# A change to a kernel

A Trainium2 kernel in raw Bass. Each change is traced through the code before it is run; then its result is given, and at the end why.

## The inputs

From the reference program:

~~~python
kernel_name = 'mk_sandwich_d1_jaxref_r8_1a6905'
_drawn_inputs = setup_inputs
def setup_inputs(seed: int=0):
    np.random.seed(seed)
    _w = jnp.asarray
    def _L0_attn_setup():
        import jax, jax.numpy as jnp
        import numpy as np
        B, N, D = (2, 256, 128)
        H, DH = (16, 64)
        key = jax.random.key(seed)
        ks = jax.random.split(key, 5)
        s = 0.02
        return {'x': jax.random.normal(ks[0], (B, N, D), dtype=jnp.float32), 'W_w': jax.random.normal(ks[1], (3 * H * DH, D), dtype=jnp.float32) * s, 'W_b': jax.random.normal(ks[2], (3 * H * DH,), dtype=jnp.float32) * s, 'out_w': jax.random.normal(ks[3], (D, H * DH), dtype=jnp.float32) * s, 'out_b': jax.random.normal(ks[4], (D,), dtype=jnp.float32) * s}
    _L0_attn_in = _L0_attn_setup()
    def _L0_ffn_setup():
        import jax, jax.numpy as jnp
        import numpy as np
        from jax import lax
        T, B, I, M, O = (32, 64, 128, 128, 128)
        def _xavier(key, shape):
            fan_out, fan_in = shape
            limit = float(np.sqrt(6.0 / (fan_in + fan_out)))
            return jax.random.uniform(key, shape, jnp.float32, -limit, limit)
        key = jax.random.key(seed)
        ks = jax.random.split(key, 9)
        x = jax.random.normal(ks[0], (T, B, I), jnp.float32)
        return {'x': x, 'wf': _xavier(ks[1], (M, I)), 'uf': _xavier(ks[2], (M, M)), 'bf': jnp.zeros((M,), jnp.float32), 'wi': _xavier(ks[3], (M, I)), 'ui': _xavier(ks[4], (M, M)), 'bi': jnp.zeros((M,), jnp.float32), 'wc': _xavier(ks[5], (M, I)), 'uc': _xavier(ks[6], (M, M)), 'bc': jnp.zeros((M,), jnp.float32), 'wo': _xavier(ks[7], (O, I)), 'uo': _xavier(ks[8], (O, M)), 'bo': jnp.zeros((O,), jnp.float32), 'in_c': jnp.zeros((M,), jnp.float32)}
    _L0_ffn_in = _L0_ffn_setup()
    _d = {'L0_attn_x': _L0_attn_in['x'], 'L0_attn_W_w': _L0_attn_in['W_w'], 'L0_attn_W_b': _L0_attn_in['W_b'], 'L0_attn_out_w': _L0_attn_in['out_w'], 'L0_attn_out_b': _L0_attn_in['out_b'], 'L0_ffn_wf': _L0_ffn_in['wf'], 'L0_ffn_uf': _L0_ffn_in['uf'], 'L0_ffn_bf': _L0_ffn_in['bf'], 'L0_ffn_wi': _L0_ffn_in['wi'], 'L0_ffn_ui': _L0_ffn_in['ui'], 'L0_ffn_bi': _L0_ffn_in['bi'], 'L0_ffn_wc': _L0_ffn_in['wc'], 'L0_ffn_uc': _L0_ffn_in['uc'], 'L0_ffn_bc': _L0_ffn_in['bc'], 'L0_ffn_wo': _L0_ffn_in['wo'], 'L0_ffn_uo': _L0_ffn_in['uo'], 'L0_ffn_bo': _L0_ffn_in['bo'], 'L0_ffn_in_c': _L0_ffn_in['in_c']}
    _x0 = _d['L0_attn_x']
    _d['L0_attn_x'] = jax.random.normal(jax.random.fold_in(jax.random.key(seed), 1), (1, 2048, 128), dtype=_x0.dtype)
    del _x0
    return _d
def setup_inputs(seed=0):
    import zlib
    import numpy as np
    out = dict(_drawn_inputs(seed))
    spreads = {'L0_ffn_bf': (0.0, 2.0),
     'L0_ffn_bi': (0.0, 0.8),
     'L0_ffn_bc': (0.0, 0.451),
     'L0_ffn_bo': (0.0, 0.1),
     'L0_ffn_in_c': (0.0, 0.1)}
    factors = {'L0_ffn_wf': 14.426, 'L0_ffn_uf': 64.0, 'L0_ffn_ui': 8.0, 'L0_ffn_uc': 2.999}
    for name, (base, spread) in spreads.items():
        noise = np.random.default_rng([zlib.crc32(name.encode()), seed]).standard_normal(out[name].shape)
        drawn = base * np.exp(spread * noise) if base else spread * noise
        out[name] = jnp.asarray(drawn.astype(out[name].dtype))
    for name, factor in factors.items():
        out[name] = (out[name] * factor).astype(out[name].dtype)
    return out
~~~

## The kernel

This version passes the check below. Parts that the changes do not touch are left out, as marked.

~~~python
from contextlib import ExitStack
import concourse.bass as bass
from concourse import mybir
F32 = mybir.dt.float32
F32R = mybir.dt.float32r
ACT = mybir.ActivationFunctionType
ALU = mybir.AluOpType
AX = mybir.AxisListType
P = 128
DH = 64
CH = 512
EPS = 1e-5
class Plan:
    def __init__(self, tokens, heads):
        self.tokens = tokens
        self.tiles = tokens // P
        self.qblk = 1024
        self.blocks = tokens // self.qblk
        self.chunks = tokens // CH
        self.pairs = heads // 2
        self.head_steps = self.blocks * self.tiles
        self.steps = 2 * self.head_steps
        assert self.blocks == 2 and self.tiles == 16 and self.chunks == 4
    def units(self, last):
        by = [[] for _ in range(self.steps)]
        half = self.tiles // 2 * self.chunks
        def spread(units, first, count):
            for i, u in enumerate(units):
                by[first + i * count // len(units)].append(u)
        for e in range(2):
            s = e * self.head_steps
            spread([("max", e, 1, i) for i in range(half)], s, 12)
            by[s + 12].append(("max_row", e, 1))
            if e == 0:
                by[s + 12].append(("out", 0))
                by[s + 12].append(("out", 1))
                by[s + 13].append(("out", 2))
                by[s + 14].append(("out", 3))
            elif not last:
                for g in range(4):
                    by[s + 13 + g].append(("value", g))
            if e == 0 or not last:
                spread([("max", 1 - e, 0, i) for i in range(half)], s + 13, 15)
                by[s + 28].append(("max_row", 1 - e, 0))
            if e == 0 and not last:
                for i in range(8):
                    by[s + 22 + i].append(("project", i // 4, i % 4))
        return by
def first_in(units, kind, *args):
    flat = [u for step in units for u in step]
    return next(i for i, u in enumerate(flat) if u[:1 + len(args)] == (kind,) + args)
def last_in(units, kind, *args):
    flat = [u for step in units for u in step]
    return max(i for i, u in enumerate(flat) if u[:1 + len(args)] == (kind,) + args)
def bass_attention_then_gated_step(nc, x, w_pair, w_out, w_ffn, vecs, ident_in, y):
    plan = Plan(x.shape[0], 2 * w_pair.shape[0])
    N, T, QB, PAIRS = plan.tokens, plan.tiles, plan.qblk, plan.pairs
    S, HS = plan.steps, plan.head_steps
    SCALE = float(DH) ** -0.5
    units, units_last = plan.units(False), plan.units(True)
    U = sum(len(s) for s in units)
    HALF = T // 2 * plan.chunks
    U0 = 4 + 8 + 4 + HALF + 1
    WQ, WK, WV, BV, BQ, BK = 0, P, 2 * P, 3 * P, 4 * P, 4 * P + 1
    assert U % 2 == 0 and (U0 + U) % 2 == U0 % 2
    NSTAT = 6
    with ExitStack() as ctx:
        def sb(name, shape, dt=F32):
            return ctx.enter_context(nc.sbuf_tensor(name, shape, dt))
        def sem(name):
            return ctx.enter_context(nc.semaphore(name))
# ... lines 72 to 76 left out
        own = [slice(0, DH), slice(DH, P)]
        other = [slice(DH, P), slice(0, DH)]
        max_row_at = [DH, 0]
        values_hi = [sb(f"values_hi{e}", [P, T, 2 * DH], F32R) for e in range(2)]
        values_lo = [sb(f"values_lo{e}", [P, T, DH + 1], F32R) for e in range(2)]
        values_full = sb("values_full", [P, T, P])
# ... lines 83 to 85 left out
        numer = sb("numer", [P, QB])
        recip = sb("recip", [P, QB])
        sums = sb("sums", [P, QB // P])
        recips = sb("recips", [P, QB // P])
        heads_out = sb("heads_out", [P, N])
# ... lines 91 to 115 left out
        CONST, OUT, TURN, ZT, GATE, HID, YT = 0, 1, 5, 9, 13, 25, 29
        ps = ctx.enter_context(nc.psum_tensor("ps", [P, 8, CH], F32))
        AUX, PV = 6, 4
        def aux(k):
            return ps[:, AUX + k % 2, :]
        def bank(v):
            return ps[:, v % 8, :]
# ... lines 123 to 125 left out
        max_in = [sem("max0_in"), sem("max1_in")]
        zeroed, consts_set = sem("zeroed"), sem("consts_set")
        xn_ready = sem("xn_ready")
        aux_full, aux_free = sem("aux_full"), sem("aux_free")
        scores_ready = sem("scores_ready")
        probs_ready, hi_ready, lo_ready = sem("probs_ready"), sem("hi_ready"), sem("lo_ready")
        pv_done = sem("pv_done")
        numer_ready = sem("numer_ready")
        sums_in, recips_ready = sem("sums_in"), sem("recips_ready")
        recip_row_in, recip_in = sem("recip_row_in"), sem("recip_in")
        heads_ready = sem("heads_ready")
        stage_hi = sem("stage_hi")
        v_hi, v_lo = sem("v_hi"), sem("v_lo")
# ... lines 139 to 149 left out
        MEMSETS = 10
        def st(n):
            b = 2 * (n % 2)
            return ps[:, b:b + 2, :]
        block = ctx.enter_context(nc.Block())
        @block.sync
        def _(sp):
            def assemble(e):
                for dst, rows, part in ((keys_full, own, 0), (keys_full, other, 1), (keys_hi, own, 0),
                                        (queries_hi, own, 2), (queries_hi, other, 2), (queries_lo, own, 3)):
                    sp.dma_start(dst[e][rows[e], :].bitcast(F32),
                                 staged[own[e], part, :].bitcast(F32)).then_inc(head_in[e], 16)
            def row_in(e, b, u):
                sp.wait_ge(aux_free, u + 1)
                r = max_row_at[e]
                sp.dma_start(queries_lo[e][r:r + 1, b * QB:(b + 1) * QB].bitcast(F32)
                             .rearrange("a (t q) -> a t q", q=P),
                             minus_max[:, :].bitcast(F32)).then_inc(max_in[e], 16)
            def spread_recips(block):
                sp.wait_ge(numer_ready, block + 2)
                sp.dma_start(sums[:, :], numer[DH:DH + 1, :].rearrange("a (p c) -> a p c", p=P)).then_inc(sums_in, 16)
                sp.wait_ge(recips_ready, block + 2)
                sp.dma_start(recip[DH:DH + 1, :].rearrange("a (p c) -> a p c", p=P), recips[:, :]).then_inc(recip_row_in, 16)
                sp.wait_ge(recip_row_in, block * 16 + 32)
                sp.dma_start(recip[0:DH, :], recip[DH:DH + 1, :].unsqueeze(1).to_broadcast([1, DH, QB])).then_inc(recip_in, 16)
            sp.dma_start(x_sb, x.rearrange("(t p) d -> p t d", p=P)).then_inc(x_in, 16)
            sp.dma_start(ident[:, :], ident_in).then_inc(const_in, 16)
            sp.dma_start(wp[:, :], w_pair[0]).then_inc(wp_in, 16)
            sp.dma_start(wo[:, :], w_out[0:P, :]).then_inc(wo_in, 16)
            sp.dma_start(vec[:, :], vecs).then_inc(const_in, 16)
            sp.wait_ge(aux_free, 4 + 8)
            sp.wait_ge(consts_set, MEMSETS)
            assemble(0)
            row_in(0, 0, U0 - 1)
            def pair(p, units, last):
                base = p * U + U0
                if not last:
                    sp.wait_ge(aux_full, base)
                    sp.dma_start(wp[:, :], w_pair[bass.ds(p + 1, 1)].rearrange("a p n -> (a p) n")
                                 ).then_inc(wp_in, 16)
                sp.wait_ge(scores_ready, p * S + 1)
                assemble(1)
                spread_recips(p * 4 - 1)
                row_in(0, 1, base + first_in(units, "max_row", 0, 1))
                sp.wait_ge(aux_full, base + last_in(units, "out") + 1)
                sp.dma_start(wo[:, :], w_out[bass.ds(p * P, P), :]).then_inc(wo_in, 16)
                spread_recips(p * 4)
                row_in(1, 0, base + first_in(units, "max_row", 1, 0))
                if not last:
                    sp.wait_ge(aux_full, base + first_in(units, "max", 1, 1) + 2)
                    assemble(0)
                spread_recips(p * 4 + 1)
                row_in(1, 1, base + first_in(units, "max_row", 1, 1))
                spread_recips(p * 4 + 2)
                if not last:
                    row_in(0, 0, base + first_in(units, "max_row", 0, 0))
            with sp.Fori(0, PAIRS - 1) as p:
                pair(p, units, False)
            pair(PAIRS - 1, units_last, True)
            spread_recips(PAIRS * 4 - 1)
            sp.wait_ge(head_in[0], 96 * PAIRS)
            sp.wait_ge(head_in[1], 96 * PAIRS)
            sp.dma_start(ffn, w_ffn).then_inc(const_in, 16)
            sp.dma_start(x_sb, x.rearrange("(t p) d -> p t d", p=P)).then_inc(x_in, 16)
            for c in range(4):
                sp.wait_ge(y_ready, c + 1)
# ... lines 216 to 219 left out
        def _(pool):
            for e in range(2):
                nc.gpsimd.memset(keys_hi[e][:, :].bitcast(F32), 0.0).then_inc(zeroed, 1)
                nc.gpsimd.memset(queries_lo[e][:, :].bitcast(F32), 0.0).then_inc(consts_set, 1)
                nc.gpsimd.memset(values_hi[e][:, :, DH:2 * DH].bitcast(F32), 1.0).then_inc(consts_set, 1)
                nc.gpsimd.memset(values_lo[e][:, :, DH:DH + 1].bitcast(F32), 0.0).then_inc(consts_set, 1)
            nc.gpsimd.memset(attn[:, :], 0.0).then_inc(consts_set, 1)
            nc.gpsimd.memset(probs[:, :, :], 0.0).then_inc(pv_done, PV0)
            nc.gpsimd.memset(numer[0:DH, :], 0.0).then_inc(consts_set, 1)
            nc.gpsimd.memset(heads_out[:, :], 0.0).then_inc(heads_ready, 1)
        @block.scalar
        def _(act):
            act.wait_ge(ln_mom, 1)
            act.wait_ge(eps_set, 1)
            nc.scalar.activation(std[:, :], moments[:, :, 1], ACT.Sqrt, bias=eps[:, 0:1]).then_inc(ln_std, 1)
            def exp_step(g, n):
                first = isinstance(g, int) and g < 2
                act.wait_ge(scores_ready, g + 1)
                if first:
                    act.wait_ge(pv_done, PV0)
                else:
                    act.wait_ge(lo_ready, g - 1)
                nc.scalar.activation(probs[:, n % 2, :].rearrange("p (b c) -> p b c", c=CH), st(n),
                                     ACT.Exp, scale=SCALE).then_inc(probs_ready, 1)
                act.wait_ge(probs_ready, g + 1)
                if not first:
                    act.wait_ge(pv_done, PV0 + g - 3)
                nc.scalar.copy(probs_hi[:, n % 4, :], probs[:, n % 2, :]).then_inc(hi_ready, 1)
            def value_hi(e):
                nc.scalar.copy(values_hi[e][:, :, 0:DH], values_full[:, :, e * DH:(e + 1) * DH]).then_inc(v_hi, 1)
            act.wait_ge(aux_free, 16)
            act.wait_ge(consts_set, MEMSETS)
            value_hi(0)
            exp_step(0, 0)
            exp_step(1, 1)
            def pair(p, units, last):
                for n in range(S):
                    g = p * S + n
                    if n == 2:
                        act.wait_ge(pv_done, PV0 + p * S)
                        value_hi(1)
                    if n == HS + 20 and not last:
                        act.wait_ge(aux_free, p * U + U0 + last_in(units, "value") + 1)
                        act.wait_ge(pv_done, PV0 + p * S + HS)
                        value_hi(0)
                    if not (last and n + 2 >= S):
                        exp_step(g + 2, n + 2)
                    if n % T == T - 1:
                        act.wait_ge(pv_done, PV0 + g + 1)
                        act.wait_ge(heads_ready, p * 4 + n // T + 2)
                        nc.scalar.copy(numer[0:DH + 1, :].rearrange("p (b c) -> p b c", c=CH),
                                       ps[0:DH + 1, PV:PV + 2, :]).then_inc(numer_ready, 1)
            with act.Fori(0, PAIRS - 1) as p:
                pair(p, units, False)
            pair(PAIRS - 1, units_last, True)
            def std_of(k):
                act.wait_ge(ln_mom, 2 + k)
                nc.scalar.activation(std[:, 4 * (k % 4):4 * (k % 4) + 4], moments[:, 4 * (k % 4):4 * (k % 4) + 4, 1],
                                     ACT.Sqrt, bias=eps[:, 0:1]).then_inc(ln_std, 1)
# ... lines 279 to 296 left out
        def _(ve):
            nc.vector.memset(eps[:, :], EPS).then_inc(eps_set, 1)
            nc.vector.memset(numer[DH:DH + 1, :], 1.0).then_inc(numer_ready, 1)
            ve.wait_ge(x_in, 16)
            for t in range(T):
                nc.vector.bn_stats(stats[:, t, :], x_sb[:, t, :]).then_inc(ln_stat, 1)
            ve.wait_ge(ln_stat, T)
            for t in range(T):
                ins = nc.vector.bn_aggr(moments[:, t, :], stats[:, t, :])
            ins.then_inc(ln_mom, 1)
            ve.wait_ge(ln_std, 1)
            nc.vector.reciprocal(rstd[:, :], std[:, :]).then_inc(ln_rstd, 1)
            ve.wait_ge(ln_rstd, 1)
            for t in range(T):
                ins = nc.vector.tensor_scalar(xn[:, t, :], x_sb[:, t, :], moments[:, t, 0:1], rstd[:, t:t + 1],
                                              ALU.subtract, ALU.mult)
                if t % 4 == 3:
                    ins.then_inc(xn_ready, 1)
            def project(u, k, part, c, count):
                cols = slice(c * CH, (c + 1) * CH)
                b = wp[:, BQ:BQ + 1] if part else wp[:, BK:BK + 1]
                ve.wait_ge(aux_full, u + 1)
                nc.vector.tensor_scalar(staged[:, 2 * part, cols], aux(k), b, None, ALU.add).then_inc(stage_hi, 1)
                ve.wait_ge(stage_hi, count)
                nc.vector.scalar_tensor_tensor(out=staged[:, 2 * part + 1, cols], in0=aux(k), scalar=b,
                                               in1=staged[:, 2 * part, cols].bitcast(F32),
                                               op0=ALU.add, op1=ALU.subtract).then_inc(aux_free, 1)
            def value(u, k, g):
                ve.wait_ge(aux_full, u + 1)
                nc.vector.tensor_tensor(values_full[:, 4 * g:4 * g + 4, :],
                                        aux(k).rearrange("p (t d) -> p t d", d=P),
                                        wp[:, BV:BV + P].unsqueeze(1).to_broadcast([P, 4, P]),
                                        ALU.add).then_inc(aux_free, 1)
            def chunk_of_max(u, k, b, i):
                ve.wait_ge(aux_full, u + 1)
                nc.vector.tensor_reduce(chunk_max[:, b, i:i + 1], aux(k), AX.X, ALU.max).then_inc(aux_free, 1)
                if i == HALF - 1:
                    ve.wait_ge(aux_free, u + 1)
                    nc.vector.tensor_reduce(row_max[:, b, :],
                                            chunk_max[:, b, :].rearrange("p (t c) -> p t c", c=plan.chunks),
                                            AX.X, ALU.max).then_inc(row_max_ready, 1)
            def write_row(u, k):
                ve.wait_ge(aux_full, u + 1)
                nc.vector.tensor_scalar(minus_max[:, :], aux(k)[0:T // 2, 0:P], -1.0, None,
                                        ALU.mult).then_inc(aux_free, 1)
            def value_lo(e, count):
                ve.wait_ge(v_hi, count)
                nc.vector.tensor_tensor(values_lo[e][:, :, 0:DH], values_full[:, :, e * DH:(e + 1) * DH],
                                        values_hi[e][:, :, 0:DH].bitcast(F32), ALU.subtract).then_inc(v_lo, 1)
            def lo_step(g, n):
                ve.wait_ge(hi_ready, g + 1)
                if not (isinstance(g, int) and g == 0):
                    ve.wait_ge(pv_done, PV0 + g - 3)
                nc.vector.tensor_tensor(probs_lo[:, n % 4, :], probs[:, n % 2, :],
                                        probs_hi[:, n % 4, :].bitcast(F32), ALU.subtract).then_inc(lo_ready, 1)
            for c in range(4):
                ve.wait_ge(aux_full, c + 1)
                nc.vector.tensor_copy(xnT[:, c * CH:(c + 1) * CH], aux(c)).then_inc(aux_free, 1)
            ve.wait_ge(zeroed, 2)
            for e in range(2):
                r = max_row_at[e]
                nc.vector.memset(keys_hi[e][r:r + 1, :].bitcast(F32), 1.0).then_inc(consts_set, 1)
            ve.wait_ge(wp_in, 16)
            for i in range(8):
                project(4 + i, 4 + i, i // 4, i % 4, i + 1)
            for g in range(4):
                value(12 + g, 12 + g, g)
            value_lo(0, 1)
            for i in range(HALF):
                chunk_of_max(16 + i, 16 + i, 0, i)
            write_row(U0 - 1, U0 - 1)
            lo_step(0, 0)
            def recips_of(block):
                ve.wait_ge(sums_in, block * 16 + 32)
                nc.vector.reciprocal(recips[:, :], sums[:, :]).then_inc(recips_ready, 1)
            def normalise(block, i):
                e, b = i // 2, i % 2
                ve.wait_ge(recip_in, block * 16 + 32)
                ve.wait_ge(heads_ready, block + 2)
                nc.vector.tensor_tensor(heads_out[own[e], b * QB:(b + 1) * QB], numer[0:DH, :],
                                        recip[0:DH, :], ALU.mult).then_inc(heads_ready, 1)
            def unit(kind, args, p, u, k, units):
                if kind == "max":
                    e, b, i = args
                    chunk_of_max(u, k, b, i)
                elif kind == "max_row":
                    if args == [0, 1]:
                        ve.wait_ge(max_in[0], p * 32 + 16)
                    elif args == [1, 0]:
                        ve.wait_ge(max_in[0], p * 32 + 32)
                    elif args == [1, 1]:
                        ve.wait_ge(max_in[1], p * 32 + 16)
                    else:
                        ve.wait_ge(max_in[1], p * 32 + 32)
                    write_row(u, k)
                elif kind == "project":
                    part, c = args
                    if part == 0 and c == 0:
                        ve.wait_ge(head_in[0], p * 96 + 96)
                        ve.wait_ge(head_in[1], p * 96 + 96)
                    project(u, k, part, c, p * 8 + 9 + 4 * part + c)
                elif kind == "value":
                    if args[0] == 0:
                        ve.wait_ge(v_hi, p * 2 + 2)
                        ve.wait_ge(v_lo, p * 2 + 2)
                    value(u, k, args[0])
                elif kind == "out":
                    cols = slice(args[0] * CH, (args[0] + 1) * CH)
                    ve.wait_ge(consts_set, MEMSETS)
                    ve.wait_ge(aux_full, u + 1)
                    nc.vector.tensor_tensor(attn[:, cols], aux(k), attn[:, cols], ALU.add).then_inc(aux_free, 1)
            def pair(p, units, last):
                base, local = p * U + U0, 0
                for n in range(S):
                    g = p * S + n
                    for i in range(max(2, len(units[n]))):
                        if i < len(units[n]):
                            kind, *args = units[n][i]
                            unit(kind, args, p, base + local, U0 + local, units)
                            local += 1
                        if i == 1 and not (last and n + 1 >= S):
                            lo_step(g + 1, n + 1)
                    if n == 2:
                        value_lo(1, p * 2 + 2)
                    if n == HS + 20 and not last:
                        value_lo(0, p * 2 + 3)
                    if n % T == 2:
                        recips_of(p * 4 + n // T - 1)
                    if n % T == 6:
                        blk = n // T
                        if blk == 1:
                            ve.wait_ge(aux_full, base + last_in(units, "out") + 1)
                        normalise(p * 4 + blk - 1, (blk + 3) % 4)
            with ve.Fori(0, PAIRS - 1) as p:
                pair(p, units, False)
            pair(PAIRS - 1, units_last, True)
            recips_of(PAIRS * 4 - 1)
            normalise(PAIRS * 4 - 1, 3)
            ve.wait_ge(gate_const, 1)
            nc.vector.tensor_tensor(gate_bias[:, :], bank(CONST)[:, 0:3], vec[:, 0:3], ALU.add).then_inc(gate_const_ready, 1)
            for c in range(4):
                cols = slice(c * CH, (c + 1) * CH)
                ve.wait_ge(out_full, c + 1)
                nc.vector.scalar_tensor_tensor(out=attn[:, cols], in0=bank(OUT + c), scalar=vec[:, 5:6],
                                               in1=attn[:, cols], op0=ALU.add, op1=ALU.add).then_inc(attn_ready, 1)
            def tiles4(v):
                return bank(v).rearrange("p (t d) -> p t d", d=P)
            def moments_of(k, src):
                t0 = 4 * (k % 4)
                if k >= 4:
                    ve.wait_ge(norms, 4 * (k - 3))
                for j in range(4):
                    nc.vector.bn_stats(stats[:, t0 + j, :], src(j)).then_inc(ln_stat, 1)
                ve.wait_ge(ln_stat, T + 4 * (k + 1))
                for j in range(4):
                    ins = nc.vector.bn_aggr(moments[:, t0 + j, :], stats[:, t0 + j, :])
                ins.then_inc(ln_mom, 1)
            def rstd_of(k):
                t0 = 4 * (k % 4)
                ve.wait_ge(ln_std, 2 + k)
                nc.vector.reciprocal(rstd[:, t0:t0 + 4], std[:, t0:t0 + 4]).then_inc(ln_rstd, 1)
                ve.wait_ge(ln_rstd, 2 + k)
            def norm_tile(dst, src, t):
                return nc.vector.tensor_scalar(dst, src, moments[:, t, 0:1], rstd[:, t:t + 1],
                                               ALU.subtract, ALU.mult)
# ... lines 462 to 481 left out
            for c in range(4):
                cols, half = slice(c * CH, (c + 1) * CH), slice(c % 2 * CH, (c % 2 + 1) * CH)
                ve.wait_ge(gates_ready, 3 * (c + 1))
                if c >= 2:
                    ve.wait_ge(c_ready, c - 1)
                nc.vector.tensor_tensor(mix[:, half], take[:, cols], fresh[:, cols], ALU.mult).then_inc(mixed, 1)
                ve.wait_ge(mixed, c + 1)
                nc.vector.scalar_tensor_tensor(out=new_c[:, cols], in0=forget[:, cols], scalar=vec[:, 4:5],
# ... lines 490 to 502 left out
        def _(pe):
            def turn4(dst, src):
                for j in range(4):
                    ins = nc.tensor.transpose(dst[:, j * P:(j + 1) * P], src(j), ident[:, :])
                return ins
            def project(u, k, part, c):
                pe.wait_ge(aux_free, u - 1)
                w = WQ if part else WK
                nc.tensor.matmul(aux(k), wp[:, w:w + P], xnT[:, c * CH:(c + 1) * CH],
                                 start=True, stop=True).then_inc(aux_full, 1)
            def value(u, k, g):
                pe.wait_ge(aux_free, u - 1)
                for j in range(4):
                    t = 4 * g + j
                    ins = nc.tensor.matmul(aux(k)[:, j * P:(j + 1) * P], xnT[:, t * P:(t + 1) * P], wp[:, WV:WV + P],
                                           start=True, stop=True)
                ins.then_inc(aux_full, 1)
            def chunk_scores(u, k, e, b, i):
                t, c = b * (T // 2) + i // plan.chunks, i % plan.chunks
                pe.wait_ge(aux_free, u - 1)
                nc.tensor.matmul(aux(k), queries_hi[e][:, t * P:(t + 1) * P], keys_full[e][:, c * CH:(c + 1) * CH],
                                 start=True, stop=True).then_inc(aux_full, 1)
            def turn_max(u, k, b, count):
                pe.wait_ge(aux_free, u - 1)
                pe.wait_ge(row_max_ready, count)
                nc.tensor.transpose(aux(k)[0:T // 2, 0:P], row_max[:, b, :], ident[:, :]).then_inc(aux_full, 1)
            def scores_chunk(g, n, c):
                hs = n % S
                e, b, jt = hs // HS, hs % HS // T, hs % T
                keys = slice(jt * P, (jt + 1) * P)
                cols = slice(b * QB + c * CH, b * QB + (c + 1) * CH)
                out = ps[:, 2 * (n % 2) + c, :]
                nc.tensor.matmul(out, keys_full[e][:, keys], queries_hi[e][:, cols], start=True, stop=False)
                return nc.tensor.matmul(out, keys_hi[e][:, keys], queries_lo[e][:, cols], start=False, stop=True)
            def pv_chunk(n, c):
                e, jt = n // HS, n % T
                first, final = jt == 0, jt == T - 1
                out = ps[:, PV + c, :]
                hi = probs_hi[:, n % 4, c * CH:(c + 1) * CH]
                nc.tensor.matmul(out, values_hi[e][:, jt, :], hi, start=first, stop=False)
                nc.tensor.matmul(out[0:DH + 1, :], values_lo[e][:, jt, :], hi, start=False, stop=False)
                return nc.tensor.matmul(out, values_hi[e][:, jt, :], probs_lo[:, n % 4, c * CH:(c + 1) * CH],
                                        start=False, stop=final)
            pe.wait_ge(const_in, 32)
            for c in range(4):
                pe.wait_ge(xn_ready, c + 1)
                if c >= 2:
                    pe.wait_ge(aux_free, c - 1)
                turn4(aux(c), lambda j: xn[:, 4 * c + j, :]).then_inc(aux_full, 1)
            pe.wait_ge(wp_in, 16)
            pe.wait_ge(aux_free, 4)
            for i in range(8):
                project(4 + i, 4 + i, i // 4, i % 4)
            for g in range(4):
                value(12 + g, 12 + g, g)
            pe.wait_ge(head_in[0], 96)
            for i in range(HALF):
                chunk_scores(16 + i, 16 + i, 0, 0, i)
            turn_max(U0 - 1, U0 - 1, 0, 1)
            pe.wait_ge(consts_set, MEMSETS)
            pe.wait_ge(max_in[0], 16)
            for n in range(2):
                scores_chunk(n, n, 0)
                scores_chunk(n, n, 1).then_inc(scores_ready, 1)
            def unit(kind, args, p, u, k):
                if kind == "max":
                    e, b, i = args
                    if i == 0 and b == 0:
                        pe.wait_ge(head_in[e], p * 96 + (96 if e == 1 else 192))
                    chunk_scores(u, k, e, b, i)
                elif kind == "max_row":
                    e, b = args
                    turn_max(u, k, b, p * 4 + {(0, 1): 2, (1, 0): 3, (1, 1): 4, (0, 0): 5}[e, b])
                elif kind == "project":
                    if args == [0, 0]:
                        pe.wait_ge(wp_in, p * 16 + 32)
                    project(u, k, *args)
                elif kind == "value":
                    value(u, k, *args)
                elif kind == "out":
                    pe.wait_ge(aux_free, u - 1)
                    if args[0] == 0:
                        pe.wait_ge(heads_ready, p * 4 + 2)
                        pe.wait_ge(wo_in, p * 16 + 16)
                    cols = slice(args[0] * CH, (args[0] + 1) * CH)
                    nc.tensor.matmul(aux(k), wo[:, :], heads_out[:, cols], start=True, stop=True).then_inc(aux_full, 1)
            def pair(p, units, last):
                base, local = p * U + U0, 0
                for n in range(S):
                    g = p * S + n
                    ahead = not (last and n + 2 >= S)
                    for i in range(max(4, len(units[n]))):
                        if i < 2 and ahead:
                            m = (n + 2) % S
                            if i == 0:
                                if m % T == 0:
                                    e, b = m // HS, m % HS // T
                                    more = 1 if n + 2 >= S else 0
                                    pe.wait_ge(max_in[e], (p + more) * 32 + 16 * (b + 1))
                                pe.wait_ge(probs_ready, g + 1)
                            ins = scores_chunk(g + 2, m, i)
                            if i == 1:
                                ins.then_inc(scores_ready, 1)
                        elif 2 <= i < 4:
                            if i == 2:
                                if n % HS == 0:
                                    pe.wait_ge(v_lo, p * 2 + 1 + n // HS)
                                if n % T == 0:
                                    pe.wait_ge(numer_ready, p * 4 + n // T + 1)
                                pe.wait_ge(lo_ready, g + 1)
                            ins = pv_chunk(n, i - 2)
                            if i == 3:
                                ins.then_inc(pv_done, 1)
                        if i < len(units[n]):
                            kind, *args = units[n][i]
                            unit(kind, args, p, base + local, U0 + local)
                            local += 1
            with pe.Fori(0, PAIRS - 1) as p:
                pair(p, units, False)
            pair(PAIRS - 1, units_last, True)
            def weight(i):
                return ffn[:, i * P:(i + 1) * P]
            pe.wait_ge(const_in, 48)
            pe.wait_ge(probs_ready, PAIRS * S)
            for k in range(3):
                ins = nc.tensor.matmul(bank(CONST)[:, k:k + 1], weight(4 + k), vec[:, 4:5], start=True, stop=True)
            ins.then_inc(gate_const, 1)
            pe.wait_ge(wo_in, 16 * (PAIRS + 1))
            pe.wait_ge(heads_ready, PAIRS * 4 + 2)
            for c in range(4):
                nc.tensor.matmul(bank(OUT + c), wo[:, :], heads_out[:, c * CH:(c + 1) * CH],
                                 start=True, stop=True).then_inc(out_full, 1)
            pe.wait_ge(gate_const_ready, 1)
            for c in range(4):
# ... lines 637 to 641 left out
            for c in range(4):
                pe.wait_ge(zT_ready, c + 1)
                for k in range(3):
# ... lines 645 to 649 left out
                    nc.tensor.matmul(bank(v), weight(k), xnT[:, c * CH:(c + 1) * CH],
                                     start=True, stop=True).then_inc(gate_full, 1)
            for c in range(4):
                pe.wait_ge(gates_ready, HID + c - 8 - GATE + 1)
                nc.tensor.matmul(bank(HID + c), weight(3), xnT[:, c * CH:(c + 1) * CH], start=True, stop=False)
                pe.wait_ge(c_ready, c + 1)
                nc.tensor.matmul(bank(HID + c), weight(7), new_c[:, c * CH:(c + 1) * CH],
                                 start=False, stop=True).then_inc(h_full, 1)
            for c in range(4):
                pe.wait_ge(h_ready, c + 1)
                pe.wait_ge(gates_ready, YT + c - 8 - GATE + 1)
                turn4(bank(YT + c), lambda j: hT[:, (4 * c + j) * P:(4 * c + j + 1) * P]).then_inc(h_turned, 1)
def kernel(**inputs):
# ... lines 663 to 686 left out
    args = [nc.dram_tensor(k, v.shape, F32, kind="ExternalInput").ap() for k, v in arrays.items()]
    y = nc.dram_tensor("out_dram", x.shape[1:], F32, kind="ExternalOutput").ap()
# ... lines 689 to 692 left out
~~~

## The check

Each version is built for the chip and then run in the instruction-level simulator with its race detector on. The run must end, and the outputs must be finite and agree with the reference within bounds. A version can fail by a data race, a semaphore race, a deadlock, NaN or inf, wrong values, a read of memory that it has not written, or a refusal by the build. The simulator fills memory that was never written with NaN and refuses most reads of bytes that still belong to an earlier tile.

## Change 1, to the kernel above

~~~diff
--- before.py
+++ after.py
@@ -20,35 +20,38 @@
         self.pairs = heads // 2
         self.head_steps = self.blocks * self.tiles
         self.steps = 2 * self.head_steps
+        self.half = self.tiles // 2 * self.chunks
+        self.early = 8
         assert self.blocks == 2 and self.tiles == 16 and self.chunks == 4
     def units(self, last):
         by = [[] for _ in range(self.steps)]
-        half = self.tiles // 2 * self.chunks
-        def spread(units, first, count):
-            for i, u in enumerate(units):
-                by[first + i * count // len(units)].append(u)
+        early, half = self.early, self.half
         for e in range(2):
             s = e * self.head_steps
-            spread([("max", e, 1, i) for i in range(half)], s, 12)
+            here = [("max", e, 1, i) for i in range(early, half)]
+            ahead = [("max", 1 - e, 0, i) for i in range(half)]
+            begun = [("max", 1 - e, 1, i) for i in range(early)]
+            for i, u in enumerate(here):
+                by[s + i // 2].append(u)
             by[s + 12].append(("max_row", e, 1))
             if e == 0:
-                by[s + 12].append(("out", 0))
-                by[s + 12].append(("out", 1))
-                by[s + 13].append(("out", 2))
-                by[s + 14].append(("out", 3))
+                for c in range(4):
+                    by[s + 13 + 2 * c].append(("out", c))
             elif not last:
                 for g in range(4):
                     by[s + 13 + g].append(("value", g))
             if e == 0 or not last:
-                spread([("max", 1 - e, 0, i) for i in range(half)], s + 13, 15)
+                for i, u in enumerate(ahead):
+                    by[s + 12 + i // 2].append(u)
                 by[s + 28].append(("max_row", 1 - e, 0))
+                for i, u in enumerate(begun):
+                    by[s + 28 + i // 2].append(u)
             if e == 0 and not last:
                 for i in range(8):
-                    by[s + 22 + i].append(("project", i // 4, i % 4))
+                    by[s + 14 + 2 * i - i // 7].append(("project", i // 4, i % 4))
         return by
-def first_in(units, kind, *args):
-    flat = [u for step in units for u in step]
-    return next(i for i, u in enumerate(flat) if u[:1 + len(args)] == (kind,) + args)
+def first_at(units, step):
+    return sum(len(s) for s in units[:step])
 def last_in(units, kind, *args):
     flat = [u for step in units for u in step]
     return max(i for i, u in enumerate(flat) if u[:1 + len(args)] == (kind,) + args)
@@ -59,8 +62,8 @@
     SCALE = float(DH) ** -0.5
     units, units_last = plan.units(False), plan.units(True)
     U = sum(len(s) for s in units)
-    HALF = T // 2 * plan.chunks
-    U0 = 4 + 8 + 4 + HALF + 1
+    HALF, EARLY = plan.half, plan.early
+    U0 = 4 + 8 + 4 + HALF + 1 + EARLY
     WQ, WK, WV, BV, BQ, BK = 0, P, 2 * P, 3 * P, 4 * P, 4 * P + 1
     assert U % 2 == 0 and (U0 + U) % 2 == U0 % 2
     NSTAT = 6
@@ -165,9 +168,10 @@
                 sp.dma_start(queries_lo[e][r:r + 1, b * QB:(b + 1) * QB].bitcast(F32)
                              .rearrange("a (t q) -> a t q", q=P),
                              minus_max[:, :].bitcast(F32)).then_inc(max_in[e], 16)
-            def spread_recips(block):
+            def gather_sums(block):
                 sp.wait_ge(numer_ready, block + 2)
                 sp.dma_start(sums[:, :], numer[DH:DH + 1, :].rearrange("a (p c) -> a p c", p=P)).then_inc(sums_in, 16)
+            def spread_recips(block):
                 sp.wait_ge(recips_ready, block + 2)
                 sp.dma_start(recip[DH:DH + 1, :].rearrange("a (p c) -> a p c", p=P), recips[:, :]).then_inc(recip_row_in, 16)
                 sp.wait_ge(recip_row_in, block * 16 + 32)
@@ -180,32 +184,38 @@
             sp.wait_ge(aux_free, 4 + 8)
             sp.wait_ge(consts_set, MEMSETS)
             assemble(0)
-            row_in(0, 0, U0 - 1)
+            row_in(0, 0, U0 - 1 - EARLY)
             def pair(p, units, last):
                 base = p * U + U0
                 if not last:
                     sp.wait_ge(aux_full, base)
                     sp.dma_start(wp[:, :], w_pair[bass.ds(p + 1, 1)].rearrange("a p n -> (a p) n")
                                  ).then_inc(wp_in, 16)
+                gather_sums(p * 4 - 1)
                 sp.wait_ge(scores_ready, p * S + 1)
                 assemble(1)
                 spread_recips(p * 4 - 1)
-                row_in(0, 1, base + first_in(units, "max_row", 0, 1))
+                row_in(0, 1, base + last_in(units, "max_row", 0, 1))
                 sp.wait_ge(aux_full, base + last_in(units, "out") + 1)
                 sp.dma_start(wo[:, :], w_out[bass.ds(p * P, P), :]).then_inc(wo_in, 16)
+                gather_sums(p * 4)
                 spread_recips(p * 4)
-                row_in(1, 0, base + first_in(units, "max_row", 1, 0))
+                row_in(1, 0, base + last_in(units, "max_row", 1, 0))
                 if not last:
-                    sp.wait_ge(aux_full, base + first_in(units, "max", 1, 1) + 2)
+                    assert first_at(units, HS) >= last_in(units, "project") + 2
+                    sp.wait_ge(aux_full, base + first_at(units, HS) + 1)
                     assemble(0)
+                gather_sums(p * 4 + 1)
                 spread_recips(p * 4 + 1)
-                row_in(1, 1, base + first_in(units, "max_row", 1, 1))
+                row_in(1, 1, base + last_in(units, "max_row", 1, 1))
+                gather_sums(p * 4 + 2)
                 spread_recips(p * 4 + 2)
                 if not last:
-                    row_in(0, 0, base + first_in(units, "max_row", 0, 0))
+                    row_in(0, 0, base + last_in(units, "max_row", 0, 0))
             with sp.Fori(0, PAIRS - 1) as p:
                 pair(p, units, False)
             pair(PAIRS - 1, units_last, True)
+            gather_sums(PAIRS * 4 - 1)
             spread_recips(PAIRS * 4 - 1)
             sp.wait_ge(head_in[0], 96 * PAIRS)
             sp.wait_ge(head_in[1], 96 * PAIRS)
@@ -227,6 +237,35 @@
             nc.gpsimd.memset(probs[:, :, :], 0.0).then_inc(pv_done, PV0)
             nc.gpsimd.memset(numer[0:DH, :], 0.0).then_inc(consts_set, 1)
             nc.gpsimd.memset(heads_out[:, :], 0.0).then_inc(heads_ready, 1)
+            def value_lo(e, count):
+                pool.wait_ge(v_hi, count)
+                nc.gpsimd.tensor_tensor(values_lo[e][:, :, 0:DH], values_full[:, :, e * DH:(e + 1) * DH],
+                                        values_hi[e][:, :, 0:DH].bitcast(F32), ALU.subtract).then_inc(v_lo, 1)
+            def normalise(block, i):
+                e, b = i // 2, i % 2
+                pool.wait_ge(recip_in, block * 16 + 32)
+                pool.wait_ge(heads_ready, block + 2)
+                nc.gpsimd.tensor_tensor(heads_out[own[e], b * QB:(b + 1) * QB], numer[0:DH, :],
+                                        recip[0:DH, :], ALU.mult).then_inc(heads_ready, 1)
+            value_lo(0, 1)
+            def pair(p, units, last):
+                base = p * U + U0
+                pool.wait_ge(heads_ready, p * 4 + 1)
+                value_lo(1, p * 2 + 2)
+                pool.wait_ge(v_lo, p * 2 + 2)
+                normalise(p * 4 - 1, 3)
+                pool.wait_ge(aux_full, base + last_in(units, "out") + 1)
+                normalise(p * 4, 0)
+                normalise(p * 4 + 1, 1)
+                if not last:
+                    pool.wait_ge(heads_ready, p * 4 + 4)
+                    value_lo(0, p * 2 + 3)
+                    pool.wait_ge(v_lo, p * 2 + 3)
+                normalise(p * 4 + 2, 2)
+            with pool.Fori(0, PAIRS - 1) as p:
+                pair(p, units, False)
+            pair(PAIRS - 1, units_last, True)
+            normalise(PAIRS * 4 - 1, 3)
         @block.scalar
         def _(act):
             act.wait_ge(ln_mom, 1)
@@ -339,10 +378,6 @@
                 ve.wait_ge(aux_full, u + 1)
                 nc.vector.tensor_scalar(minus_max[:, :], aux(k)[0:T // 2, 0:P], -1.0, None,
                                         ALU.mult).then_inc(aux_free, 1)
-            def value_lo(e, count):
-                ve.wait_ge(v_hi, count)
-                nc.vector.tensor_tensor(values_lo[e][:, :, 0:DH], values_full[:, :, e * DH:(e + 1) * DH],
-                                        values_hi[e][:, :, 0:DH].bitcast(F32), ALU.subtract).then_inc(v_lo, 1)
             def lo_step(g, n):
                 ve.wait_ge(hi_ready, g + 1)
                 if not (isinstance(g, int) and g == 0):
@@ -361,21 +396,16 @@
                 project(4 + i, 4 + i, i // 4, i % 4, i + 1)
             for g in range(4):
                 value(12 + g, 12 + g, g)
-            value_lo(0, 1)
             for i in range(HALF):
                 chunk_of_max(16 + i, 16 + i, 0, i)
-            write_row(U0 - 1, U0 - 1)
+            write_row(16 + HALF, 16 + HALF)
+            for i in range(EARLY):
+                chunk_of_max(17 + HALF + i, 17 + HALF + i, 1, i)
             lo_step(0, 0)
             def recips_of(block):
                 ve.wait_ge(sums_in, block * 16 + 32)
                 nc.vector.reciprocal(recips[:, :], sums[:, :]).then_inc(recips_ready, 1)
-            def normalise(block, i):
-                e, b = i // 2, i % 2
-                ve.wait_ge(recip_in, block * 16 + 32)
-                ve.wait_ge(heads_ready, block + 2)
-                nc.vector.tensor_tensor(heads_out[own[e], b * QB:(b + 1) * QB], numer[0:DH, :],
-                                        recip[0:DH, :], ALU.mult).then_inc(heads_ready, 1)
-            def unit(kind, args, p, u, k, units):
+            def unit(kind, args, p, u, k):
                 if kind == "max":
                     e, b, i = args
                     chunk_of_max(u, k, b, i)
@@ -409,29 +439,17 @@
                 base, local = p * U + U0, 0
                 for n in range(S):
                     g = p * S + n
-                    for i in range(max(2, len(units[n]))):
-                        if i < len(units[n]):
-                            kind, *args = units[n][i]
-                            unit(kind, args, p, base + local, U0 + local, units)
-                            local += 1
-                        if i == 1 and not (last and n + 1 >= S):
-                            lo_step(g + 1, n + 1)
-                    if n == 2:
-                        value_lo(1, p * 2 + 2)
-                    if n == HS + 20 and not last:
-                        value_lo(0, p * 2 + 3)
-                    if n % T == 2:
+                    if not (last and n + 1 >= S):
+                        lo_step(g + 1, n + 1)
+                    for kind, *args in units[n]:
+                        unit(kind, args, p, base + local, U0 + local)
+                        local += 1
+                    if n % T == 4:
                         recips_of(p * 4 + n // T - 1)
-                    if n % T == 6:
-                        blk = n // T
-                        if blk == 1:
-                            ve.wait_ge(aux_full, base + last_in(units, "out") + 1)
-                        normalise(p * 4 + blk - 1, (blk + 3) % 4)
             with ve.Fori(0, PAIRS - 1) as p:
                 pair(p, units, False)
             pair(PAIRS - 1, units_last, True)
             recips_of(PAIRS * 4 - 1)
-            normalise(PAIRS * 4 - 1, 3)
             ve.wait_ge(gate_const, 1)
             nc.vector.tensor_tensor(gate_bias[:, :], bank(CONST)[:, 0:3], vec[:, 0:3], ALU.add).then_inc(gate_const_ready, 1)
             for c in range(4):
@@ -558,7 +576,9 @@
             pe.wait_ge(head_in[0], 96)
             for i in range(HALF):
                 chunk_scores(16 + i, 16 + i, 0, 0, i)
-            turn_max(U0 - 1, U0 - 1, 0, 1)
+            turn_max(16 + HALF, 16 + HALF, 0, 1)
+            for i in range(EARLY):
+                chunk_scores(17 + HALF + i, 17 + HALF + i, 0, 1, i)
             pe.wait_ge(consts_set, MEMSETS)
             pe.wait_ge(max_in[0], 16)
             for n in range(2):
@@ -590,33 +610,31 @@
                 base, local = p * U + U0, 0
                 for n in range(S):
                     g = p * S + n
-                    ahead = not (last and n + 2 >= S)
-                    for i in range(max(4, len(units[n]))):
-                        if i < 2 and ahead:
-                            m = (n + 2) % S
-                            if i == 0:
-                                if m % T == 0:
-                                    e, b = m // HS, m % HS // T
-                                    more = 1 if n + 2 >= S else 0
-                                    pe.wait_ge(max_in[e], (p + more) * 32 + 16 * (b + 1))
-                                pe.wait_ge(probs_ready, g + 1)
-                            ins = scores_chunk(g + 2, m, i)
-                            if i == 1:
-                                ins.then_inc(scores_ready, 1)
-                        elif 2 <= i < 4:
-                            if i == 2:
-                                if n % HS == 0:
-                                    pe.wait_ge(v_lo, p * 2 + 1 + n // HS)
-                                if n % T == 0:
-                                    pe.wait_ge(numer_ready, p * 4 + n // T + 1)
-                                pe.wait_ge(lo_ready, g + 1)
-                            ins = pv_chunk(n, i - 2)
-                            if i == 3:
-                                ins.then_inc(pv_done, 1)
-                        if i < len(units[n]):
-                            kind, *args = units[n][i]
-                            unit(kind, args, p, base + local, U0 + local)
-                            local += 1
+                    work = [(u, base + local + i, U0 + local + i) for i, u in enumerate(units[n])]
+                    local += len(work)
+                    def aux_unit():
+                        if work:
+                            (kind, *args), u, k = work.pop(0)
+                            unit(kind, args, p, u, k)
+                    if not (last and n + 2 >= S):
+                        m = (n + 2) % S
+                        if m % T == 0:
+                            e, b = m // HS, m % HS // T
+                            pe.wait_ge(max_in[e], (p + (n + 2) // S) * 32 + 16 * (b + 1))
+                        pe.wait_ge(probs_ready, g + 1)
+                        scores_chunk(g + 2, m, 0)
+                        scores_chunk(g + 2, m, 1).then_inc(scores_ready, 1)
+                    aux_unit()
+                    if n % HS == 0:
+                        pe.wait_ge(v_lo, p * 2 + 1 + n // HS)
+                    if n % T == 0:
+                        pe.wait_ge(numer_ready, p * 4 + n // T + 1)
+                    pe.wait_ge(lo_ready, g + 1)
+                    pv_chunk(n, 0)
+                    aux_unit()
+                    pv_chunk(n, 1).then_inc(pv_done, 1)
+                    while work:
+                        aux_unit()
             with pe.Fori(0, PAIRS - 1) as p:
                 pair(p, units, False)
             pair(PAIRS - 1, units_last, True)
~~~

### Trace

1. Hunks in order:
   - `Plan`: `half`, `early = 8`, new placement of max, out and project units; `first_at` replaces `first_in`.
   - `U0` gains EARLY.
   - SP: `gather_sums` split from `spread_recips`; `assemble(0)` gets a new threshold (sums, recip, staged, head_in).
   - Pool gains `value_lo` and `normalise` (values_lo, heads_out, v_lo, heads_ready); Vector loses both.
   - Vector: `lo_step` goes first in each step, `recips_of` moves to `n % T == 4`.
   - Vector and PE prologues gain eight (0,1) chunks.
   - PE step: scores, unit, PV half, unit, PV half, remaining units.

2. Unit counts. Half 0 holds 24 here, 1 row, 4 out, 32 ahead, 1 row, 8 begun and 8 project units, 78 in all. Half 1 holds 24+1+4+32+1+8 = 70. U = 148, even. U0 = 4+8+4+32+1+8 = 57, so `U % 2 == 0` holds and `aux(k)` alternates banks 6 and 7 across pairs. Prologue units are 16..47, row 48, early 49..56; the next is 57. `row_in(0, 0, U0 - 1 - EARLY)` names 48, matching `write_row(16 + HALF, ...)`.

3. Is every chunk of a maximum computed once? Head 0, b=1: chunks 0..7 come from the prologue or the previous pair's steps 60..63, 8..31 from steps 0..11. Head 1, b=1: 0..7 from steps 28..31, 8..31 from 32..43. The last pair begins head 1 in half 0 and begins nothing in half 1. `if i == HALF - 1` fires once per set, so `row_max_ready` reads 1,2,3,4,5 as `turn_max` expects.

4. Can early chunks overwrite `chunk_max[:, 1]` while it is needed? At step 28 they overwrite chunks reduced at step 11. That reduction raised `row_max_ready`, PE transposed at step 12, and Vector waited `aux_full` for that row. The order is closed. Their operands are the same head's as the b=0 chunks, whose i=0 unit already waited `head_in[e]`; `assemble` fills both halves of queries_hi, so b=1 columns exist.

5. Do projects at steps 14..27 overwrite `staged` under `assemble(1)`? The first Vector project waits `head_in[0]` and `head_in[1]` at p*96+96, the full counts of both assemblies. PE waits `wp_in` at p*16+32 before reading the new weights. SP reaches `assemble(1)` after `numer_ready >= p*4+1` and `scores_ready`, neither of which needs step 14. No cycle.

6. Does `assemble(0)` read `staged` early? SP waits `aux_full >= base + first_at(units, HS) + 1`. first_at is 78; that unit's matmul waited `aux_free >= base + 77`, so units through index 76 are finished. Step 27 holds two ahead units and the last project; step 28 alone adds three more, so the last project is well below 76 and the assert holds. For the overwritten head 0 operands, scores 31 are issued at PE step 29, before that matmul. The Trainium skill states that matmuls start and complete in program order, so those reads are finished.

7. Pool `value_lo`. ACT writes values_hi after waiting `aux_free` for values_full, then raises `v_hi`; Pool waits 1, then p*2+2, then p*2+3. For values_lo[1], ACT first waited `pv_done` of all previous pairs; for values_lo[0], `PV0 + p*S + HS`. PE's old reads therefore precede the overwrite. PE waits `v_lo` p*2+1 and p*2+2, and Vector waits `v_lo` p*2+2 before refilling values_full. All operands are SBUF, as Pool requires; the subtraction is an ordinary two-input operation.

8. Pool `normalise`. Initially heads_ready is 1. For block -1 it waits `recip_in >= 16` and `heads_ready >= 1`. Is numer[0:DH] already set? SP waited `consts_set >= MEMSETS`, 8 from Pool plus 2 from Vector, before that recip transfer, so its memset is covered. Results raise heads_ready to 4p+2, 4p+3, 4p+4, 4p+5. `pool.wait_ge(heads_ready, p * 4 + 4)` comes after the third, not before it. Output on partitions 64..127 from inputs on 0..63 is also the removed Vector form; the Trainium skill does not say that Pool forbids that shift. No Pool instruction here reads heads_out, so the skill's warning about stale reads across Q7 cores has nothing to act on; recip and, after block -1, numer come from other writers via semaphores.

9. Heads_out against PE. Outs at 13, 15, 17 and 19 wait `heads_ready >= p*4+2`, the previous pair's last block. Block p*4 is preceded by Pool's `aux_full` wait for the final out, so no old columns are lost. The tail waits `PAIRS * 4 + 2`, Pool's final value.

10. Split SP transfers. Can `gather_sums` overwrite sums being inverted? The previous `spread_recips` waited `recips_ready`. Can recip be overwritten during a multiplication? ACT's next numer copy waits the preceding heads_ready; gather waits numer_ready, and spread follows gather. Recips is rewritten only after the next sums_in, whose transfer follows the previous `recip_row_in` wait. Closed.

11. Deadlock, pair start: gather needs numer_ready p*4+1, Vector step 4 inverts, Pool multiplies after ACT step 2's `v_hi`, and PE outs wait only at step 13. Middle: SP waits for out at PE step 19, then gathers block p*4 for Vector at the end of step 20; that needs Vector only through step 19. Row (1,0) at step 28 feeds scores issued at step 30. End: `recips_of` at step 52, row (0,0) at step 60, scores at step 62. ACT's copy at step 63 needs block p*4+2; its Pool chain needs ACT step 52 and Vector step 52. All edges point backward.

12. Does first-placed `lo_step` stall? At Vector step n it wants `hi_ready g+2` and `pv_done PV0+g-2`. Scores g+1 are issued at the start of PE step n-1, and PV g-3 is three steps old. PE at step n needs `lo_ready g+1`, produced by Vector step n-1. Probs and probs_lo slots retain their previous waits. `aux_unit` is called inside its own iteration, so its `work` list is current; the while loop drains it and unit order matches Vector.

13. PV banks 4 and 5 retain the `pv_done`/`numer_ready` handshake, scores banks 0..3 retain `probs_ready`, and aux banks their `aux_free` waits. Some buffer declarations and tail lines are left out; the visible tail reaches Pool's last result through `heads_ready` and `out_full`.

14. No fault was followed to a failure. The riskiest new access is Pool's write of heads_out, closed by its `aux_full` wait after the final out and PE's heads_ready wait. Residual doubt lies in Pool operand handling and omitted lines. The forecast is a pass.

Verdict before the run: it passes the check (chance of passing: 87 in 100).

### Result

The version passed the check.

## Why change 1 passed

A near version failed with a data race:

~~~text
RaceCondition: Serialization hazard (Pool instruction with Q7 core 4 writing SBUF partitions 64-79 then Pool instruction with Q7 core 0 writing SBUF partitions 64-79): the earlier instruction is Pool instruction #19 and engine Pool is only synchronized with Pool instructions through #18 when the current instruction issues; two Q7 cores both reading, or both writing, the same 16 SBUF partitions at the same time can corrupt data and hang the Pool engine (seen on trn2 hardware). Make the Pool engine wait for the earlier instruction's completion before it issues the current one.
Earlier instruction:
[cut]
~~~

From that version to this one:

~~~diff
--- before.py
+++ after.py
@@ -251,5 +251,7 @@
             def pair(p, units, last):
                 base = p * U + U0
+                pool.wait_ge(heads_ready, p * 4 + 1)
                 value_lo(1, p * 2 + 2)
+                pool.wait_ge(v_lo, p * 2 + 2)
                 normalise(p * 4 - 1, 3)
                 pool.wait_ge(aux_full, base + last_in(units, "out") + 1)
@@ -257,5 +259,7 @@
                 normalise(p * 4 + 1, 1)
                 if not last:
+                    pool.wait_ge(heads_ready, p * 4 + 4)
                     value_lo(0, p * 2 + 3)
+                    pool.wait_ge(v_lo, p * 2 + 3)
                 normalise(p * 4 + 2, 2)
             with pool.Fori(0, PAIRS - 1) as p:
~~~

The place most likely to break is Pool's alternation of `value_lo` and `normalise`. `value_lo` spans 128 partitions from start 0, so core 4 writes 64-79. `normalise` with `i` 2 or 3 has e = 1 and writes `heads_out[own[1], ...]`, starting at partition 64; cores count from the operand's start, so core 0 writes 64-79. The tensors differ, but the 16 partitions are the same.

The rule comes from the message: two cores writing the same 16 partitions need a completion wait between the instructions. The skill page adds that consecutive Pool instructions are no barrier between cores.

The passing version has `pool.wait_ge(v_lo, p * 2 + 2)` before `normalise(p * 4 - 1, 3)` and `pool.wait_ge(v_lo, p * 2 + 3)` before `normalise(p * 4 + 2, 2)`. For the reverse order, `heads_ready` reaches 4p+5 after block p*4+2, which is what the next pair's opening wait asks for.

The near version lacks these waits. Its message fits a `value_lo` followed by an e = 1 `normalise`, likely the first pair; it does not name which. Removing single waits was not run. The `p * 4 + 4` wait follows an e = 0 block that starts at 0, so the core map is the same there and the printed code shows no need for it.

On a chip. No chip run of this version is shown, and a pass in the simulator leaves that open.

The trace in hindsight. The forecast was right, but no step reached the deciding point. Step 7 lists waits on `v_lo` by PE and Vector and omits Pool's own two. Step 8 notes the output on partitions 64..127, then considers only stale reads ("has nothing to act on"); that is true for reads but leaves write against write on shared partitions unexamined. Step 14 is false in "closed by its `aux_full` wait": that wait stood in the near version, which still failed, and the real risk is closed by Pool's two `v_lo` waits and its opening `heads_ready` wait. The other counts hold on recounting, including U = 148, U0 = 57 and the last project at index 68. The pass settles the doubt about Pool operand handling for the simulator; the tail lines left out were not traced.

To carry over. When work moves to Pool, map each operand's partitions to Q7 cores from its start partition, and between neighbouring Pool instructions whose different cores write (or read) the same 16 partitions look for a wait on the earlier one's completion, even if the tensors differ.
